# A change to a kernel

A Trainium2 kernel in raw Bass. Each change is traced through the code before it is run; then its result is given, and at the end why.

## The inputs

From the reference program:

~~~python
kernel_name = 'mk_prb_d1_jaxref_r2_206248'
_drawn_inputs = setup_inputs
def setup_inputs(seed: int=0):
    np.random.seed(seed)
    _w = jnp.asarray
    def _L0_attn_setup():
        import jax, jax.numpy as jnp
        import numpy as np
        B, L, E, H = (4, 2048, 512, 16)
        D = E // H
        EPS = 0.0001
        key = jax.random.key(seed)
        k1, k2, k3 = jax.random.split(key, 3)
        x = jax.random.normal(k1, (B, L, E), dtype=jnp.float32)
        W_qkv = jax.random.normal(k2, (E, 3 * E), dtype=jnp.float32) * (1.0 / np.sqrt(E))
        b_qkv = jnp.zeros((3 * E,), dtype=jnp.float32)
        W_out = jax.random.normal(k3, (E, E), dtype=jnp.float32) * (1.0 / np.sqrt(E))
        b_out = jnp.zeros((E,), dtype=jnp.float32)
        return {'x': x, 'W_qkv': W_qkv, 'b_qkv': b_qkv, 'W_out': W_out, 'b_out': b_out}
    _L0_attn_in = _L0_attn_setup()
    def _L0_ffn_setup():
        import jax, jax.numpy as jnp
        import numpy as np
        N_EXPERT_CAPACITY = 2
        key = jax.random.key(seed)
        k1, k2, k3, k4 = jax.random.split(key, 4)
        B, S, D, E, F = (8, 512, 512, 8, 1024)
        x = jax.random.normal(k1, (B, S, D), dtype=jnp.float32)
        choice_w = jax.random.uniform(k2, (E, D), dtype=jnp.float32, minval=-1.0, maxval=1.0) * (1.0 / np.sqrt(D))
        w1 = jax.random.uniform(k3, (E, D, F), dtype=jnp.float32, minval=-1.0, maxval=1.0) * (1.0 / np.sqrt(D))
        w2 = jax.random.uniform(k4, (E, F, D), dtype=jnp.float32, minval=-1.0, maxval=1.0) * (1.0 / np.sqrt(F))
        return {'x': x, 'choice_w': choice_w, 'w1': w1, 'w2': w2}
    _L0_ffn_in = _L0_ffn_setup()
    _d = {'L0_attn_x': _L0_attn_in['x'], 'L0_attn_W_qkv': _L0_attn_in['W_qkv'], 'L0_attn_b_qkv': _L0_attn_in['b_qkv'], 'L0_attn_W_out': _L0_attn_in['W_out'], 'L0_attn_b_out': _L0_attn_in['b_out'], 'L0_ffn_choice_w': _L0_ffn_in['choice_w'], 'L0_ffn_w1': _L0_ffn_in['w1'], 'L0_ffn_w2': _L0_ffn_in['w2']}
    _x0 = _d['L0_attn_x']
    _d['L0_attn_x'] = jax.random.normal(jax.random.fold_in(jax.random.key(seed), 1), (2, 4096, 512), dtype=_x0.dtype)
    del _x0
    return _d
def setup_inputs(seed=0):
    import zlib
    import numpy as np
    out = dict(_drawn_inputs(seed))
    spreads = {'L0_attn_b_qkv': (0.0, 0.1), 'L0_attn_b_out': (0.0, 0.1)}
    factors = {}
    for name, (base, spread) in spreads.items():
        noise = np.random.default_rng([zlib.crc32(name.encode()), seed]).standard_normal(out[name].shape)
        drawn = base * np.exp(spread * noise) if base else spread * noise
        out[name] = jnp.asarray(drawn.astype(out[name].dtype))
    for name, factor in factors.items():
        out[name] = (out[name] * factor).astype(out[name].dtype)
    return out
~~~

## The kernel

This version passes the check below. Parts that the changes do not touch are left out, as marked.

~~~python
from contextlib import ExitStack
import numpy as np
import concourse.bass as bass
from concourse import mybir
ALU = mybir.AluOpType
ACT = mybir.ActivationFunctionType
AX = mybir.AxisListType
F32 = mybir.dt.float32
F32R = mybir.dt.float32r
BF16 = mybir.dt.bfloat16
I32 = mybir.dt.int32
P = 128
B, L, D = 2, 4096, 512
H, HD = 16, 32
E, F = 8, 1024
CAP = L * 2 // E
KD = D // P
G = KD
HPG = P // HD
KF = F // P
BLK = 512
TPB = BLK // P
NBLK = L // BLK
NT = L // P
ROW = D + E
LN_EPS = 1e-5
NORM_EPS = 1e-4
UNITS = B * CAP // BLK
HALVES = CAP // BLK
# ... lines 30 to 36 stand in the diff
XN_TILES = B * NBLK * TPB
RES = 2
BASE = BLK
ROUTE = BITS + 4
C_IDENT, C_BLOCK, C_LOWER, C_IOTA, C_COS, C_SIN, C_EIGHT, C_TILE, C_PCOL, C_HEAD, C_END = np.cumsum(
    [0, P, P, P, P, NT, NT, 8, NT, 1, HPG]).tolist()
def constants():
# ... lines 44 to 57 left out
    bits = np.zeros((P, 2 * NT), np.int32)
# ... lines 59 to 61 left out
class Steps:
    def __init__(self, eng, sem):
        self.eng, self.sem, self.base, self.n, self.outer = eng, sem, 0, 0, []
    def did(self, ins):
        ins.then_inc(self.sem, 1)
        self.n += 1
    def wait(self):
        self.eng.wait_ge(self.sem, self.base + self.n)
    def enter(self, turn, per_turn):
        self.outer.append((self.base, self.n, per_turn))
        self.base, self.n = self.base + self.n + turn * per_turn, 0
    def leave(self, turns):
        base, n, per_turn = self.outer.pop()
        assert self.n == per_turn, f"{self.n} steps in a body of {per_turn}"
        self.base, self.n = base, n + turns * per_turn
def build(nc, x, w_qkv, b_qkv, w_out, b_out, choice_w, w1, w2, consts, bits, out, scratch):
    xf = x.rearrange("b l d -> (b l) d")
    of = out.rearrange("b l d -> (b l) d")
# ... lines 80 to 82 left out
    pieces, eights = cells.rearrange("(n c) -> n c", c=P), cells.rearrange("(n c) -> n c", c=E)
    with ExitStack() as ctx:
        def sem(name):
            return ctx.enter_context(nc.semaphore(name))
        def keep(name, shape, dt=F32):
            return ctx.enter_context(nc.sbuf_tensor(name, shape, dt))
        ps = ctx.enter_context(nc.psum_tensor("ps", [P, 8, 512], F32))
        con = keep("con", [P, C_END])
        bit = keep("bit", [P, 2 * NT], I32)
# ... lines 92 to 101 left out
        which = keep("which", [P, 1])
# ... lines 103 to 106 left out
        ident = con[:, C_IDENT:C_BLOCK]
        same_block = con[:, C_BLOCK:C_LOWER]
        earlier = con[:, C_LOWER:C_IOTA]
        with ExitStack() as early:
            def sb(name, shape, dt=F32):
                return early.enter_context(nc.sbuf_tensor(name, shape, dt))
# ... lines 113 to 115 left out
            wo_hi = sb("wo_hi", [P, KD, D], F32R)
            wo_lo = sb("wo_lo", [P, KD, D], F32R)
# ... lines 118 to 120 left out
            bk = sb("bk", [P, D])
            bv = sb("bv", [P, D])
# ... lines 123 to 126 left out
            work = sb("work", [P, 2, G, 132])
            xo = sb("xo", [P, 2 + RES, D])
            bo = sb("bo", [P, D])
            bq = sb("bq", [P, KD])
            logit = sb("logit", [P, NT, E])
# ... lines 132 to 141 stand in the diff
            thr = sb("thr", [P, 2], I32)
            cand = sb("cand", [P, 2], I32)
# ... lines 144 to 146 left out
        probE = route[:, 0, :].rearrange("p (e t) -> p e t", e=E)
        probT, mark = (route[:, i, :].rearrange("p (h c) -> p h c", h=2) for i in (1, 2))
        xT_raw = route[:, 0:2, :].rearrange("p a (k c) -> p (a k) c", c=P)
        x_half = (xo[:, 2:4, :], xo[:, 0:2, :])
        by_pe = {0: 0, 1: 1, NBLK: 2, NBLK + 1: 3}
# ... lines 152 to 157 stand in the diff
            return qT[:, part, L // 2:].rearrange("p (k d) -> p k d", k=KD)
        def q_part(pair, par):
            return pair[:, 1, :, :, :].rearrange("p g t c -> p (g t c)")[:, par * D:(par + 1) * D].rearrange(
                "p (g c) -> p g c", g=G)
        with ExitStack() as late:
            def sb(name, shape, dt=F32):
                return late.enter_context(nc.sbuf_tensor(name, shape, dt))
# ... lines 165 to 173 left out
            rows = sb("rows", [P, TPB, KD, P])
# ... lines 175 to 182 left out
        with ExitStack() as between:
            def sb(name, shape, dt=F32):
                return between.enter_context(nc.sbuf_tensor(name, shape, dt))
            sb("below_lists", [P, 2 * KD * (3 * D + E) + G * L + 2 * KD * D + KD * BLK])
# ... lines 187 to 194 stand in the diff
        xn_stored = [sem(f"xn_stored{s}") for s in range(2)]
        dve_steps = sem("dve_steps")
        wo_ready, wo_hi_ready = sem("wo_ready"), sem("wo_hi_ready")
        w_ready, w_hi_ready = sem("w_ready"), sem("w_hi_ready")
        var_ready, std_ready = sem("var_ready"), sem("std_ready")
        tr_done, xT_hi_ready, xT_ready = sem("tr_done"), sem("xT_hi_ready"), sem("xT_ready")
        mm_done, lg_read = sem("mm_done"), sem("lg_read")
        k_read, v_read = sem("k_read"), sem("v_read")
        q_read = sem("q_read")
        k_hi_ready, k_ready, vv_ready = sem("k_hi_ready"), sem("k_ready"), sem("vv_ready")
        kv_zero, kv_done = sem("kv_zero"), sem("kv_done")
        sums_ready = sem("sums_ready")
        q_hi_ready, q_ready, ctx_done = sem("q_hi_ready"), sem("q_ready"), sem("ctx_done")
        sin_ready, o_raw, o_ready = sem("sin_ready"), sem("o_raw"), sem("o_ready")
        otr_done, oT_hi_ready, oT_ready = sem("otr_done"), sem("oT_hi_ready"), sem("oT_ready")
        out_done, fin = sem("out_done"), sem("fin")
        base_in, base_ready = [sem(f"base_in{s}") for s in range(2)], sem("base_ready")
        out_stored = [sem(f"out_stored{s}") for s in range(RES)]
        soft_sub, soft_exp, prob_ready, prob_stored = sem("soft_sub"), sem("soft_exp"), sem("prob_ready"), sem("prob_stored")
# ... lines 214 to 231 left out
        def _(sp):
# ... lines 233 to 236 left out
            def store_normed(j, s):
                sp.wait_ge(xn_ready, j * TPB + (2 * s + 2))
                sp.dma_start(normed[bass.ds(j * BLK + 2 * s * P, 2 * P), :].rearrange("(t p) d -> p t d", p=P),
                             x_half[s]).then_inc(xn_stored[s], 16)
# ... lines 241 to 243 left out
            def load_pieces(j, s):
                for i in range(HPG):
                    sp.dma_start(
                        xn[i * HD:(i + 1) * HD, 2 * s:2 * s + 2, :].rearrange("r t (a c) -> r (t a) c", c=P),
                        normed[bass.ds(j * BLK + 2 * s * P, 2 * P), i * P:(i + 1) * P].rearrange(
                            "(t r) c -> r t c", r=HD)).then_inc(pieces_in[s], 16)
            def load_weights(part):
                if part == O:
                    sp.dma_start(raw_weights(part), w_out.rearrange("(k p) d -> p k d", p=P)).then_inc(w_in[part], 16)
                    return
                for i in range(HPG):
                    sp.dma_start(raw_weights(part)[i * HD:(i + 1) * HD, :, :],
                                 w_qkv[i * P:(i + 1) * P, part * D:(part + 1) * D].rearrange("(k j) d -> j k d", j=HD)
# ... lines 257 to 280 stand in the diff
                                 w1[bass.ds(e, 1), i * P:(i + 1) * P, :].rearrange("e (k p) f -> p (e k) f", p=HD)
                                 ).then_inc(w1_in, 16)
            def load_w2(e):
                sp.dma_start(w2_raw[:, :, :], w2[bass.ds(e, 1), :, :].rearrange("e (k p) d -> p (e k) d", p=P)
                             ).then_inc(w2_in, 16)
            for b in range(B):
                def next_x(j, s):
                    sp.wait_ge(xn_stored[s], j * 16)
                    load_x(j, s)
                def next_pieces(j, s):
                    sp.wait_ge(xn_stored[s], (j + 1) * 16)
                    apart(sp)
                    sp.wait_ge(xT_ready, (j - 1) * TPB + 2 * s + 2)
# ... lines 294 to 323 left out
                if b == B - 1:
                    sp.wait_ge(mm_done, AHEAD + B * NBLK * 12)
                    load_w1(0)
                    sp.wait_ge(q_ready, B * NT)
                    load_w2(0)
            with sp.Fori(0, E) as e:
                nxt_e = (e + 1) % E
                sp.wait_ge(w1_ready, (e + 1) * KF)
                load_w1(nxt_e)
                sp.wait_ge(w2_ready, (e + 1) * KF)
                load_w2(nxt_e)
            sp.wait_ge(w1_in, HPG * 16 * (E + 1))
            sp.wait_ge(w2_in, 16 * (E + 1))
            for s in range(2):
                sp.wait_ge(xn_stored[s], 16 * B * NBLK)
            for s in range(RES):
                sp.wait_ge(out_stored[s], 16 * B * NT // RES)
            sp.wait_ge(prob_stored, DMA_AHEAD + 16 * B)
            for b in range(B):
                sp.wait_ge(added[b], 16 * E * SLOT_TILES)
# ... lines 344 to 357 stand in the diff
                    rows[:, tt, a, :], None, pieces[:, :],
                    bass.IndirectOffsetOnAxis(ap=idx_row[:, b, tile, a:a + 1], axis=0)).then_inc(rows_in[tt], 16)
            def gather_gain(unit, tt):
                col = unit * TPB + tt
                nc.gpsimd.indirect_dma_start(gain[:, unit % 2, tt, :], None, eights[:, :],
                                             bass.IndirectOffsetOnAxis(ap=idx_gain[:, col:col + 1], axis=0)
                                             ).then_inc(gain_in[unit % 2], 16)
# ... lines 365 to 450 left out
        def _(act):
            def sqrt(j, s):
                act.wait_ge(var_ready, j * 2 + s + 1)
                nc.scalar.activation(std[:, :], var1[:, :], ACT.Sqrt).then_inc(std_ready, 1)
            def turned_hi(j, t, matmuls, bank=7):
                act.wait_ge(tr_done, by_pe[j] * TPB + t + 1)
                if matmuls is not None:
                    act.wait_ge(mm_done, AHEAD + matmuls)
                nc.scalar.copy(xT_hi[:, :, t * P:(t + 1) * P],
                               ps[:, bank, :].rearrange("p (k c) -> p k c", k=KD)).then_inc(xT_hi_ready, 1)
# ... lines 461 to 470 left out
            def first_unit(t):
                if t == 10:
                    act.wait_ge(w1_in, HPG * 16)
# ... lines 474 to 479 left out
            def q_weights(m):
                sl = slice(m * P, (m + 1) * P)
                nc.scalar.copy(wq_hi[:, :, sl], raw_weights(Q)[:, :, sl]).then_inc(w_hi_ready, 1)
            act.wait_ge(w_in[Q], HPG * 16)
            q_weights(0)
            turned_hi(0, 0, None, 4)
            turned_hi(0, 1, None, 5)
            act.wait_ge(ch_turned, 1)
            nc.scalar.copy(wq_hi[:, :, 3 * D:3 * D + E], ch).then_inc(ch_hi_ready, 1)
            q_weights(1)
            turned_hi(0, 2, None, 6)
# ... lines 491 to 499 stand in the diff
                    act.wait_ge(mm_done, AHEAD + n * 12 + products)
                    nc.scalar.activation(qT[:, m, bass.ds(i * BLK, BLK)], ps[:, bank, :], ACT.Relu,
                                         bias=bq[:, m:m + 1]).then_inc(q_read, 1)
                def k_high(n, t):
                    act.wait_ge(k_read, AHEAD + n * TPB + t + 1)
                    act.wait_ge(kv_done, AHEAD + n * TPB + max(t - 1, 0))
                    nc.scalar.activation(k_hi[:, t % 2, :], kf, ACT.Relu).then_inc(k_hi_ready, 1)
                def block(i):
                    n = b * NBLK + i
                    sqrt(n + 1, 0)
                    q_out(n, i, 0, 5, 1)
                    q_out(n, i, 1, 6, 2)
                    q_out(n, i, 2, 5, 3)
# ... lines 513 to 533 stand in the diff
                q_out(n_last, NBLK - 1, 0, 5, 1)
                for t in range(TPB):
                    if b < B - 1 and t < 2:
                        sqrt(n_last + 1, t)
                    k_high(n_last, t)
# ... lines 539 to 546 left out
                def step(t, ring):
# ... lines 548 to 553 left out
                    if t < NT:
                        act.wait_ge(ctx_done, b * NT + t + 1)
                        act.wait_ge(o_raw, AHEAD + b * NT + t)
                        nc.scalar.activation(work[:, 0, :, :], ps[:, 0:4, 132:264], ACT.Copy,
                                             scale=con[:, bass.ds(C_SIN + t, 1)]).then_inc(sin_ready, 1)
# ... lines 559 to 567 left out
                    elif t == NT:
                        for tt in range(TPB):
                            turned_hi(n_last + 1, tt, None, tt)
                    if t == 2:
                        act.wait_ge(xn_stored[1], 16 * min((b + 1) * NBLK + 1, B * NBLK))
                    if t >= 2:
                        held, uses = (t - 2) % RES, b * (NT // RES) + (t - 2) // RES
                        act.wait_ge(out_done, AHEAD + b * NT + t - 1)
                        if uses > 0:
# ... lines 577 to 583 stand in the diff
                        act.wait_ge(up_done, n * KF + m + 1)
                        act.wait_ge(h_ready, AHEAD + n * KF + max(m - 1, 0))
                        nc.scalar.activation(hf[:, m % 2, :], ps[:, m % 2, :], ACT.Silu).then_inc(silu_done, 1)
# ... lines 587 to 597 left out
                    for tt in range(TPB):
# ... lines 599 to 605 left out
                        if u == UNITS - 1:
                            if tt == 0:
                                act.wait_ge(w1_in, (e + 2) * (HPG * 16))
# ... lines 609 to 611 left out
        def _(dve):
            me = Steps(dve, dve_steps)
            def norm_stats(j, s):
                src = x_half[s]
                dve.wait_ge(x_in[s], (j + 1) * 16)
                for tt in range(2):
                    me.did(nc.vector.bn_stats(stats[:, tt, :], src[:, tt, :]))
# ... lines 619 to 639 stand in the diff
                        dve.wait_ge(tr_done, turn * TPB - 2 + 2 * s)
# ... lines 641 to 654 stand in the diff
                nc.vector.transpose(
                    xT_raw.rearrange("p k (a r) -> p a k r", a=HPG),
                    xn[:, t, :].rearrange("p (a k j) -> p a k j", a=HPG, k=KD)).then_inc(pieces_turned, 1)
            def pieces_lo(j, t):
                dve.wait_ge(xT_hi_ready, j * TPB + t + 1)
                sl = slice(t * P, (t + 1) * P)
                nc.vector.tensor_tensor(xT_lo[:, :, sl], xT_raw, xT_hi[:, :, sl].bitcast(F32),
                                        ALU.subtract).then_inc(xT_ready, 1)
            def turned_lo(j, t, bank=7):
                dve.wait_ge(xT_hi_ready, j * TPB + t + 1)
                sl = slice(t * P, (t + 1) * P)
                nc.vector.tensor_tensor(xT_lo[:, :, sl], ps[:, bank, :].rearrange("p (k c) -> p k c", k=KD),
                                        xT_hi[:, :, sl].bitcast(F32), ALU.subtract).then_inc(xT_ready, 1)
# ... lines 668 to 687 left out
            def list_tail(b, turn, copies, bank=4):
# ... lines 689 to 693 left out
                nc.vector.tensor_tensor(idx_quad[:, :, :],
                                        idx_v[:, :].rearrange("p (a t) -> p a t", a=1).to_broadcast([P, HPG, 8]),
                                        con[:, C_HEAD:C_END].rearrange("p (a t) -> p a t", t=1).to_broadcast([P, HPG, 8]),
                                        ALU.mult).then_inc(idx_known, 1)
# ... lines 698 to 702 left out
            def list_rows(b, turn, bank=4):
                dve.wait_ge(idx_spread, turn + 1)
                nc.vector.tensor_scalar(idx_row[:, b, :, :].rearrange("p t a -> p a t"),
                                        ps[:, bank, 32:64].rearrange("p (a t) -> p a t", a=HPG), float(KD), which[:, :],
                                        ALU.mult, ALU.add).then_inc(idx_ready, 1)
            def w1_low(m, ready):
                dve.wait_ge(w1_hi_ready, ready)
                sl = slice(m * P, (m + 1) * P)
                nc.vector.tensor_tensor(w1_lo[:, :, sl], w1_raw[:, :, sl], w1_hi[:, :, sl].bitcast(F32),
# ... lines 712 to 718 stand in the diff
                                    ).then_inc(rows_turned, 1)
            def rows_lo(unit, tt):
                dve.wait_ge(xi_hi_ready, unit * TPB + tt + 1)
                sl = slice(tt * P, (tt + 1) * P)
                nc.vector.tensor_tensor(xi_lo[:, :, sl], rowsT[:, tt % 2, :, :],
                                        xi_hi[:, :, sl].bitcast(F32), ALU.subtract).then_inc(xi_ready, 1)
# ... lines 725 to 736 left out
            def first_unit(t):
                if t in (17, 21, 25, 29):
                    rows_turn(0, (t - 17) // 4)
                elif t in (19, 23, 27, 31):
# ... lines 741 to 748 stand in the diff
                nc.vector.tensor_tensor(wq_lo[:, :, sl], raw_weights(Q)[:, :, sl], wq_hi[:, :, sl].bitcast(F32),
                                        ALU.subtract).then_inc(w_ready, 1)
            q_weights(0)
            turned_lo(0, 0, 4)
            turned_lo(0, 1, 5)
            dve.wait_ge(ch_hi_ready, 1)
            nc.vector.tensor_tensor(wq_lo[:, :, 3 * D:3 * D + E], ch, wq_hi[:, :, 3 * D:3 * D + E].bitcast(F32),
                                    ALU.subtract)
            q_weights(1)
# ... lines 758 to 771 stand in the diff
                me.did(nc.vector.tensor_reduce(fold[:, 0, :], ident.rearrange("p (a r) -> p r a", a=HPG), AX.X, ALU.add))
                me.wait()
                for i in range(1, HPG):
# ... lines 775 to 781 stand in the diff
                me.wait()
                apart(dve)
                def v_out(n, tile, t, products):
                    par = t % 2
                    dve.wait_ge(mm_done, AHEAD + n * 12 + products)
                    nc.vector.tensor_tensor(vf[:, :, 0:P].rearrange("p (a g) c -> p a g c", a=2),
                                            ps[:, 5:7, 0:HALF].rearrange("p a (g c) -> p a g c", c=P),
                                            bv[:, :].rearrange("p (a g c) -> p a g c", a=2, c=P),
                                            ALU.add).then_inc(v_read, 1)
                    nc.vector.tensor_copy(logit[:, bass.ds(tile, 1), :].rearrange("p t e -> p (t e)"),
                                          ps[:, 6, HALF:HALF + E]).then_inc(lg_read, 1)
                    dve.wait_ge(v_read, AHEAD + n * TPB + t + 1)
                    v = vf[:, :, 0:VW]
                    for trig, c in ((0, C_COS), (1, C_SIN)):
                        me.did(nc.vector.tensor_scalar(vv_hi[:, par, :, trig, 0:VW], v,
                                                       con[:, bass.ds(c + tile, 1)], None, ALU.mult))
                    me.wait()
                    for trig, c in ((0, C_COS), (1, C_SIN)):
                        last = nc.vector.scalar_tensor_tensor(
                            vv_lo[:, par, :, trig, 0:VW], v, con[:, bass.ds(c + tile, 1)],
                            vv_hi[:, par, :, trig, 0:VW].bitcast(F32), ALU.mult, ALU.subtract)
                    last.then_inc(vv_ready, 1)
                def k_out(n, t, products):
                    dve.wait_ge(mm_done, AHEAD + n * 12 + products)
                    nc.vector.tensor_tensor(kf, ps[:, 4, :], bk[:, :], ALU.add).then_inc(k_read, 1)
                def k_low(n, t):
                    par = t % 2
# ... lines 809 to 825 stand in the diff
                    me.enter(turn, N_BLOCK)
                    n = b * NBLK + turn + 1
                    for s in range(2):
# ... lines 829 to 838 stand in the diff
                    norm_half(n_last + 1, 0, 2)
                for t in range(TPB):
                    v_out(n_last, (NBLK - 1) * TPB + t, t, 2 * t + 2)
                    k_out(n_last, t, 2 * t + 3)
                    k_low(n_last, t)
# ... lines 844 to 847 left out
                def softmax_start():
                    me.did(nc.vector.tensor_reduce(top[:, :], logit[:, :, :], AX.X, ALU.max))
                    me.wait()
                    nc.vector.tensor_tensor(logit[:, :, :], logit[:, :, :],
                                            top[:, :].rearrange("p (t e) -> p t e", e=1).to_broadcast([P, NT, E]),
                                            ALU.subtract).then_inc(soft_sub, 1)
# ... lines 854 to 887 left out
                def count(s):
# ... lines 889 to 891 left out
                    for h in range(2):
                        last = nc.vector.tensor_scalar(mark[:, h, :], probT[:, h, :], cand[:, h:h + 1].bitcast(F32),
# ... lines 894 to 904 left out
                def rank_marks():
                    for h in range(2):
# ... lines 907 to 909 left out
                        last = nc.vector.tensor_scalar(equal[:, h, :], probT[:, h, :], t_h, None, ALU.is_equal, ALU.add,
# ... lines 911 to 960 left out
                def step(t, ring):
# ... lines 962 to 977 left out
                    if t < NT:
# ... lines 979 to 982 left out
                        me.wait()
                        o4 = o[:, :, 0:P].rearrange("p g (h c) -> p g h c", h=HPG)
                        r4 = rden[:, :, :].rearrange("p g (h c) -> p g h c", c=1).to_broadcast([P, G, HPG, HD])
                        nc.vector.tensor_tensor(o4, o4, r4, ALU.mult).then_inc(o_ready, 1)
# ... lines 987 to 992 left out
                    if t == NT + 1 and b < B - 1:
                        for tt in range(TPB):
                            turned_lo(n_last + 1, tt, tt)
                    if b == B - 1:
                        first_marks(t)
                        first_unit(t)
                stage2_steps(step)
# ... lines 1000 to 1007 stand in the diff
                    of_e = e + 1 if of_b == 0 else e
                    for m in range(KF):
# ... lines 1010 to 1013 left out
                        me.wait()
                        nc.vector.tensor_tensor(h_lo[:, m, :], hf[:, m % 2, :], h_hi[:, m, :].bitcast(F32),
                                                ALU.subtract).then_inc(h_ready, 1)
                        if u == 0:
                            dve.wait_ge(w2_hi_ready, e * KF + m + 1)
                            nc.vector.tensor_tensor(w2_lo[:, m, :], w2_raw[:, m, :], w2_hi[:, m, :].bitcast(F32),
                                                    ALU.subtract).then_inc(w2_ready, 1)
# ... lines 1021 to 1028 left out
                    for tt in range(TPB):
# ... lines 1030 to 1032 left out
                        if made and tt == 1:
                            list_rows(of_b, turn)
# ... lines 1035 to 1041 stand in the diff
                (a_hi, a_lo), (b_hi, b_lo) = lhs, rhs
                nc.tensor.matmul(dst, a_hi, b_hi, start=start, stop=False, skip_group_check=True)
                nc.tensor.matmul(dst, a_hi, b_lo, start=False, stop=False, skip_group_check=True)
                return nc.tensor.matmul(dst, a_lo, b_hi, start=False, stop=stop, skip_group_check=True)
            def pair(ab, *where):
                return tuple(a[where] for a in ab)
            xT, wq, wo = (xT_hi, xT_lo), (wq_hi, wq_lo), (wo_hi, wo_lo)
            al = slice(None)
            def turn_x(j, t, bank=7):
                pe.wait_ge(xp_ready, by_pe[j] * TPB + (t + 1))
                if bank == 7 and j > 0:
                    pe.wait_ge(xT_ready, j * TPB + t)
                for k in range(KD):
                    last = nc.tensor.transpose(ps[:, bank, k * P:(k + 1) * P], xn[:, t, k * P:(k + 1) * P], ident)
                last.then_inc(tr_done, 1)
            def make_list(turn, c):
                if c == 0:
                    pe.wait_ge(fin, AHEAD + B * NT)
                    pe.wait_ge(idx_ready, AHEAD + turn)
                pe.wait_ge(list_dve, turn * 4 + (c + 1))
                for j in range(8):
                    last = nc.tensor.matmul(ps[:, 4, 16:32], one_lo[:, c % 2, j, :], pay[:, c * 8 + j, :],
                                            start=(c == 0 and j == 0), stop=(c == 3 and j == 7),
                                            skip_group_check=True)
                last.then_inc(list_pe, 1)
            def spread(turn, bank=4):
                pe.wait_ge(idx_known, turn + 1)
# ... lines 1069 to 1071 left out
            def first_list(t):
                if t == 8:
                    pe.wait_ge(list_dve, 4)
                    for j in range(NT):
                        last = nc.tensor.matmul(ps[:, 7, 16:32], first_lo[:, j // 8, j % 8, :], first_pay[:, j, :],
                                                start=j == 0, stop=j == NT - 1, skip_group_check=True)
# ... lines 1078 to 1090 stand in the diff
            for b in range(B):
                def q_half(m, bank, half):
                    cols = slice(half * HALF, (half + 1) * HALF)
                    for k in range(KD):
                        last = product(ps[:, bank, cols], pair(wq, al, k, slice(m * P, (m + 1) * P)),
                                       pair(xT, al, k, cols), k == 0, k == KD - 1)
                    if half == 1:
                        last.then_inc(mm_done, 1)
                def q_rest(m, bank):
                    for k in range(KD):
                        last = product(ps[:, bank, :], pair(wq, al, k, slice(m * P, (m + 1) * P)),
                                       pair(xT, al, k, al), k == 0, k == KD - 1)
                    last.then_inc(mm_done, 1)
                def v_of(t):
                    tok = slice(t * P, (t + 1) * P)
                    for bank, cols in ((5, slice(2 * D, 2 * D + HALF)), (6, slice(2 * D + HALF, 3 * D + E))):
                        for k in range(KD):
                            last = product(ps[:, bank, 0:cols.stop - cols.start], pair(xT, al, k, tok),
                                           pair(wq, al, k, cols), k == 0, k == KD - 1)
                    last.then_inc(mm_done, 1)
                def k_of(t):
                    tok = slice(t * P, (t + 1) * P)
                    for k in range(KD):
                        last = product(ps[:, 4, :], pair(xT, al, k, tok), pair(wq, al, k, slice(D, 2 * D)),
                                       k == 0, k == KD - 1)
                    last.then_inc(mm_done, 1)
                def kv(n, t):
# ... lines 1118 to 1120 left out
                    for g in range(G):
                        cols = slice(g * P, (g + 1) * P)
                        last = product(ps[:, g, 0:2 * VW].rearrange("p (a c) -> p a c", a=2),
# ... lines 1124 to 1132 left out
                def block(n, first):
# ... lines 1134 to 1146 left out
                    for t in range(TPB):
                        if t == 0:
                            if first:
                                pe.wait_ge(w_ready, KD + 1)
                            pe.wait_ge(q_read, AHEAD + n * KD + 3)
                        else:
# ... lines 1153 to 1160 stand in the diff
                            pe.wait_ge(q_read, AHEAD + n * KD + 4)
# ... lines 1162 to 1169 stand in the diff
                    pe.wait_ge(v_read, AHEAD + (n + 1) * TPB)
                    q_half(0, 5, 0)
                    kv(n, TPB - 1)
                block(b * NBLK, True)
                with pe.Fori(1, NBLK - 1) as i:
# ... lines 1175 to 1197 left out
                def step(t, ring):
                    par = ring % 2
                    if t < NT:
# ... lines 1201 to 1203 left out
                        for g in range(G):
                            last = product(ps[:, g, 0:264].rearrange("p (a c) -> p a c", a=2), (qh[:, g, :], ql[:, g, :]),
                                           (sum_hi[:, g, :, :], sum_lo[:, g, :, :]), True, True)
                        last.then_inc(ctx_done, 1)
                    if t == 0:
                        exchange(0)
                        for h in range(2):
                            last = nc.tensor.transpose(ps[:, 7, h * P:(h + 1) * P],
# ... lines 1212 to 1226 left out
                    if t >= 1 and not (t > NT):
# ... lines 1228 to 1233 left out
                        for g in range(G):
                            last = nc.tensor.transpose(ps[:, 6, g * P:(g + 1) * P], work[:, 1, g, 0:P], ident)
# ... lines 1236 to 1240 left out
                    if t >= 2:
# ... lines 1242 to 1246 left out
                        for k in range(KD):
                            last = product(ps[:, 5 - par, :], pair((k_hi, k_lo), al, par, slice(k * P, (k + 1) * P)),
                                           pair(wo, al, k, al), k == 0, k == KD - 1)
                        last.then_inc(out_done, 1)
# ... lines 1251 to 1254 left out
                    if t == NT + 1:
                        exchange(BITS + 3)
# ... lines 1257 to 1263 stand in the diff
                    pe.wait_ge(xT_ready, (n_last + 1) * TPB + TPB)
                    pe.wait_ge(fin, AHEAD + (b + 1) * NT - 1)
            xi, w1s, w2s, hs = (xi_hi, xi_lo), (w1_hi, w1_lo), (w2_hi, w2_lo), (h_hi, h_lo)
            with pe.Fori(0, E) as e:
                for u in range(UNITS):
                    n = e * UNITS + u
                    pe.wait_ge(xi_ready, (n + 1) * TPB)
                    for m in range(KF):
# ... lines 1272 to 1274 left out
                        for k in range(KD):
                            last = product(ps[:, m % 2, :], pair(w1s, al, k, slice(m * P, (m + 1) * P)),
                                           pair(xi, al, k, al), k == 0, k == KD - 1)
                        last.then_inc(up_done, 1)
                        if u % HALVES == 0 and m >= 4:
                            make_list(e * B + (u // HALVES + 1), m - 4)
                    for tt in range(TPB):
                        pe.wait_ge(y_ready, AHEAD + n * TPB + max(tt - 1, 0))
                        for k in range(KF):
# ... lines 1284 to 1287 left out
                            last = product(ps[:, 2 + tt % 2, :], pair(hs, al, k, slice(tt * P, (tt + 1) * P)),
# ... lines 1289 to 1294 left out
def kernel(**inputs):
# ... lines 1296 to 1299 left out
    table, bits = constants()
# ... lines 1301 to 1308 left out
~~~

## The check

Each version is built for the chip and then run in the instruction-level simulator with its race detector on. The run must end, and the outputs must be finite and agree with the reference within bounds. A version can fail by a data race, a semaphore race, a deadlock, NaN or inf, wrong values, a read of memory that it has not written, or a refusal by the build. The simulator fills memory that was never written with NaN and refuses most reads of bytes that still belong to an earlier tile. The race detector takes semaphore waits and drains, with what follows from them, as order. Queue order serves between TensorE's matmuls and transposes, except in the row-tile case below; on another engine it does not order a compute instruction's write after an earlier compute instruction's read, whatever the distance. It also counts as data races, when nothing orders them, two engines on one PSUM bank and 32-partition quadrant, reads included; two matmuls from different row tiles of one tiling mode into one bank and quadrant; and two Pool instructions in which different Q7 cores both read or both write the same 16 partitions, the cores being counted from each operand's start partition. A wait on an engine's compute instruction covers its earlier compute instructions. Most reads of SBUF or PSUM bytes last written under another tensor's name are refused, padding included.

## Change 1, to the kernel above

~~~diff
--- before.py
+++ after.py
@@ -30,7 +30,7 @@
 SLOT_TILES = CAP // P
 BITS = 30
 VW = P + 2
-CON_LOADS = 4
+CON_LOADS = 3
 HALF = D // 2
 Q, K, V, O = range(4)
 AHEAD, DMA_AHEAD = 1, 16
@@ -132,10 +132,10 @@
             prob = sb("prob", [P, NT, E])
             route = sb("route", [P, 3, 2 * P])
             stats = sb("stats", [P, 2, 6])
-            mv = sb("mv", [P, 2, 2])
+            mv = sb("mv", [P, 2, 2, 2])
             var1 = sb("var1", [P, 2])
             std = sb("std", [P, 2])
-            rstd = sb("rstd", [P, 2])
+            rstd = sb("rstd", [P, 2, 2])
             newt = sb("newt", [P, 2])
             rden = sb("rden", [P, G, HPG])
             top = sb("top", [P, NT])
@@ -152,6 +152,7 @@
         kf = work[:, 0, :, :].rearrange("p g c -> p (g c)")[:, 0:D]
         vf = work[:, 1, :, :]
         ch_rows = kf[0:E, :]
+        ch_perm = work[0:E, 1, :, :].rearrange("p g c -> p (g c)")[:, 0:D]
         ch = ps[:, 3, 512 - KD * E:].rearrange("p (k e) -> p k e", k=KD)
         sum_hi, sum_lo = vv_hi[:, 0, :, :, :], vv_lo[:, 0, :, :, :]
         def raw_weights(part):
@@ -187,8 +188,9 @@
             first_lo = sb("first_lo", [P, 4, 8, P], BF16)
             first_hi = sb("first_hi", [P, NT, 8], BF16)
             first_pay = sb("first_pay", [P, NT, 16], BF16)
-        table_in, con_in = sem("table_in"), sem("con_in")
+        ident_in, table_in, bits_in, con_in, bo_in = sem("ident_in"), sem("table_in"), sem("bits_in"), sem("con_in"), sem("bo_in")
         w_in = [sem(f"w{part}_in") for part in "qkvo"]
+        ch_perm_ready = sem("ch_perm_ready")
         ch_in, ch_turned, ch_hi_ready = sem("ch_in"), sem("ch_turned"), sem("ch_hi_ready")
         x_in, xn_ready = [sem(f"x_in{s}") for s in range(2)], sem("xn_ready")
         xp_ready, pieces_in, pieces_turned = sem("xp_ready"), [sem(f"pieces_in{s}") for s in range(2)], sem("pieces_turned")
@@ -257,24 +259,21 @@
                                  ).then_inc(w_in[part], 16)
             load_x(0, 0)
             load_x(0, 1)
-            sp.dma_start(con[:, :], consts).then_inc(table_in, 16)
-            sp.dma_start(bit[:, :], bits).then_inc(table_in, 16)
+            sp.dma_start(ident, consts[:, C_IDENT:C_BLOCK]).then_inc(ident_in, 16)
+            sp.dma_start(ch_rows, choice_w[:, :]).then_inc(ch_in, 16)
             load_weights(Q)
-            with nc.allow_non_contiguous_dma("router rows in the order of the pieces"):
-                for k in range(KD):
-                    sp.dma_start(ch_rows[:, k * P:(k + 1) * P].rearrange("e (i j) -> e i j", j=HD),
-                                 choice_w.rearrange("e (i k j) -> e k i j", i=HPG, k=KD)[:, k, :, :]
-                                 ).then_inc(ch_in, 16)
+            sp.dma_start(con[:, C_BLOCK:C_END], consts[:, C_BLOCK:C_END]).then_inc(table_in, 16)
             load_weights(V)
             with nc.allow_non_contiguous_dma("small transposed load"):
                 sp.dma_start(bq[:, :], b_qkv[0:D].rearrange("(m p) -> p m", p=P)).then_inc(con_in, 16)
-            for n, dst in ((1, bk), (2, bv)):
+            for n, dst in ((2, bv), (1, bk)):
                 sp.dma_start(dst[:, :], b_qkv[n * D:(n + 1) * D].rearrange("(a d) -> a d", a=1).to_broadcast([P, D])
                              ).then_inc(con_in, 16)
-            sp.dma_start(bo[:, :], b_out.rearrange("(a d) -> a d", a=1).to_broadcast([P, D])).then_inc(con_in, 16)
             load_weights(K)
             store_normed(0, 0)
             store_normed(0, 1)
+            sp.dma_start(bit[:, :], bits).then_inc(bits_in, 16)
+            sp.dma_start(bo[:, :], b_out.rearrange("(a d) -> a d", a=1).to_broadcast([P, D])).then_inc(bo_in, 16)
             def load_w1(e):
                 for i in range(HPG):
                     sp.dma_start(w1_raw[i * HD:(i + 1) * HD, :, :],
@@ -344,14 +343,19 @@
         @block.gpsimd
         def _(pool):
             nc.gpsimd.memset(zero[:, :], 0.0)
-            pool.wait_ge(table_in, 2 * 16)
+            pool.wait_ge(ch_in, 16)
+            nc.gpsimd.tensor_copy(ch_perm.rearrange("e (k i j) -> e i k j", k=KD, i=HPG),
+                                  ch_rows.rearrange("e (i k j) -> e i k j", k=KD, i=HPG)).then_inc(ch_perm_ready, 1)
+            pool.wait_ge(table_in, 16)
             nc.gpsimd.tensor_copy(iota_bf[:, :], con[:, C_IOTA:C_COS]).then_inc(kv_zero, 1)
             pool.wait_ge(w_in[O], 16)
-            nc.gpsimd.tensor_copy(wo_hi[:, :, :], raw_weights(O)).then_inc(wo_hi_ready, 1)
-            pool.wait_ge(wo_hi_ready, 1)
-            nc.gpsimd.tensor_tensor(wo_lo[:, :, :], raw_weights(O), wo_hi[:, :, :].bitcast(F32), ALU.subtract
-                                    ).then_inc(wo_ready, 1)
-            pool.wait_ge(con_in, CON_LOADS * 16)
+            for k in range(KD):
+                nc.gpsimd.tensor_copy(wo_hi[:, k, :], raw_weights(O)[:, k, :]).then_inc(wo_hi_ready, 1)
+            for k in range(KD):
+                pool.wait_ge(wo_hi_ready, k + 1)
+                nc.gpsimd.tensor_tensor(wo_lo[:, k, :], raw_weights(O)[:, k, :], wo_hi[:, k, :].bitcast(F32), ALU.subtract
+                                        ).then_inc(wo_ready, 1)
+            pool.wait_ge(bo_in, 16)
             def gather_piece(unit, tt, a):
                 b, tile = unit // HALVES, unit % HALVES * TPB + tt
                 nc.gpsimd.indirect_dma_start(
@@ -491,9 +495,10 @@
             turned_hi(0, 3, None, 7)
             q_weights(2)
             q_weights(3)
-            for part in (V, K):
+            def kv_weights(part):
                 act.wait_ge(w_in[part], HPG * 16)
                 nc.scalar.copy(wq_hi[:, :, part * D:(part + 1) * D], raw_weights(part)).then_inc(w_hi_ready, 1)
+            kv_weights(V)
             act.wait_ge(con_in, CON_LOADS * 16)
             for b in range(B):
                 def q_out(n, i, m, bank, products):
@@ -513,21 +518,27 @@
                     sqrt(n + 1, 1)
                     q_out(n, i, 3, 4, 4)
                     for t in range(TPB):
+                        k_high(n, t)
                         pieces_hi(b * (NBLK - 2) + i - 1, t)
-                        k_high(n, t)
                 def first_block(n):
                     q_out(n, 0, 0, 5, 1)
                     q_out(n, 0, 1, 6, 2)
+                    if n == 0:
+                        kv_weights(K)
                     q_out(n, 0, 2, 5, 3)
                     q_out(n, 0, 3, 4, 4)
                     sqrt(n + 1, 0)
-                    for t in range(TPB):
-                        turned_hi(n + 1, t, n * 12 + (2 * t + 6))
-                        k_high(n, t)
-                        if t == 0:
-                            sqrt(n + 1, 1)
+                    k_high(n, 0)
+                    sqrt(n + 1, 1)
+                    k_high(n, 1)
+                    turned_hi(n + 1, 0, n * 12 + 6)
+                    k_high(n, 2)
+                    turned_hi(n + 1, 1, n * 12 + 8)
+                    turned_hi(n + 1, 2, n * 12 + 10)
+                    k_high(n, 3)
+                    turned_hi(n + 1, 3, n * 12 + 12)
                 first_block(b * NBLK)
-                act.wait_ge(wo_ready, 1)
+                act.wait_ge(wo_ready, KD)
                 with act.Fori(1, NBLK - 1) as i:
                     block(i)
                 n_last = (b + 1) * NBLK - 1
@@ -577,7 +588,7 @@
                             act.wait_ge(out_stored[held], uses * 16)
                         nc.scalar.copy(xo[:, held, :], ps[:, 5 - par, :]).then_inc(fin, 1)
                 stage2_steps(step)
-            with act.Fori(0, E) as e:
+            for e in range(E):
                 for u in range(UNITS):
                     n = e * UNITS + u
                     for m in range(KF):
@@ -619,21 +630,26 @@
                 me.wait()
                 apart(dve)
                 for tt in range(2):
-                    me.did(nc.vector.bn_aggr(mv[:, tt, :], stats[:, tt, :]))
-                me.wait()
-                nc.vector.tensor_scalar(var1[:, :], mv[:, :, 1], LN_EPS, None, ALU.add).then_inc(var_ready, 1)
-            def norm_rows(j, s, turn=None):
+                    me.did(nc.vector.bn_aggr(mv[:, s, tt, :], stats[:, tt, :]))
+                me.wait()
+                nc.vector.tensor_scalar(var1[:, :], mv[:, s, :, 1], LN_EPS, None, ALU.add).then_inc(var_ready, 1)
+            def norm_store(s):
+                src = x_half[s]
+                for tt in range(2):
+                    nc.vector.tensor_scalar(src[:, tt, :], src[:, tt, :], mv[:, s, tt, 0:1], rstd[:, s, tt:tt + 1],
+                                            ALU.subtract, ALU.mult).then_inc(xn_ready, 1)
+            def norm_rows(j, s, turn=None, store=True):
                 src = x_half[s]
                 dve.wait_ge(std_ready, j * 2 + s + 1)
-                me.did(nc.vector.reciprocal(rstd[:, :], std[:, :]))
-                me.wait()
-                me.did(nc.vector.tensor_tensor(newt[:, :], rstd[:, :], rstd[:, :], ALU.mult))
+                me.did(nc.vector.reciprocal(rstd[:, s, :], std[:, :]))
+                me.wait()
+                me.did(nc.vector.tensor_tensor(newt[:, :], rstd[:, s, :], rstd[:, s, :], ALU.mult))
                 me.wait()
                 me.did(nc.vector.tensor_tensor(newt[:, :], newt[:, :], var1[:, :], ALU.mult))
                 me.wait()
                 me.did(nc.vector.tensor_scalar(newt[:, :], newt[:, :], -0.5, 1.5, ALU.mult, ALU.add))
                 me.wait()
-                me.did(nc.vector.tensor_tensor(rstd[:, :], rstd[:, :], newt[:, :], ALU.mult))
+                me.did(nc.vector.tensor_tensor(rstd[:, s, :], rstd[:, s, :], newt[:, :], ALU.mult))
                 me.wait()
                 if turn is not None:
                     if turn > 0:
@@ -641,14 +657,13 @@
                     for tt in range(2):
                         nc.vector.tensor_scalar(
                             xn[:, 2 * s + tt, :].rearrange("p (k i j) -> p i k j", k=KD, i=HPG),
-                            src[:, tt, :].rearrange("p (i k j) -> p i k j", k=KD, i=HPG), mv[:, tt, 0:1],
-                            rstd[:, tt:tt + 1], ALU.subtract, ALU.mult).then_inc(xp_ready, 1)
-                for tt in range(2):
-                    nc.vector.tensor_scalar(src[:, tt, :], src[:, tt, :], mv[:, tt, 0:1], rstd[:, tt:tt + 1],
-                                            ALU.subtract, ALU.mult).then_inc(xn_ready, 1)
-            def norm_half(j, s, turn=None):
+                            src[:, tt, :].rearrange("p (i k j) -> p i k j", k=KD, i=HPG), mv[:, s, tt, 0:1],
+                            rstd[:, s, tt:tt + 1], ALU.subtract, ALU.mult).then_inc(xp_ready, 1)
+                if store:
+                    norm_store(s)
+            def norm_half(j, s, turn=None, store=True):
                 norm_stats(j, s)
-                norm_rows(j, s, turn)
+                norm_rows(j, s, turn, store)
             def turn_pieces(n, turns, t):
                 dve.wait_ge(pieces_in[t // 2], (turns + 1) * (HPG * 16))
                 dve.wait_ge(mm_done, AHEAD + n * 12 + (2 * t + 6))
@@ -712,7 +727,7 @@
                                         ALU.subtract).then_inc(w1_ready, 1)
             def rows_turn(unit, tt):
                 dve.wait_ge(rows_in[tt], (unit + 1) * 64)
-                if tt >= 2 or not isinstance(unit, int):
+                if tt >= 2 or unit > 0:
                     dve.wait_ge(xi_ready, unit * TPB + tt - 1)
                 nc.vector.transpose(rowsT[:, tt % 2, :, :].rearrange("p k (a r) -> p a k r", a=HPG),
                                     rows[:, tt, :, :].rearrange("p a (k j) -> p a k j", k=KD)
@@ -741,8 +756,8 @@
                     rows_lo(0, (t - 19) // 4)
                 elif t in (24, 26, 28, 30):
                     w1_low((t - 24) // 2, (t - 24) // 2 + 1)
-            norm_half(0, 0, 0)
-            norm_half(0, 1, 0)
+            norm_half(0, 0, 0, False)
+            norm_half(0, 1, 0, False)
             def q_weights(m):
                 dve.wait_ge(w_hi_ready, m + 1)
                 sl = slice(m * P, (m + 1) * P)
@@ -758,14 +773,16 @@
             turned_lo(0, 2, 6)
             turned_lo(0, 3, 7)
             q_weights(2)
+            norm_store(0)
             q_weights(3)
+            norm_store(1)
             for step, part in enumerate((V, K)):
                 dve.wait_ge(w_hi_ready, KD + step + 1)
                 hi, lo = (a[:, :, part * D:(part + 1) * D] for a in (wq_hi, wq_lo))
                 nc.vector.tensor_tensor(lo[:, :, :], raw_weights(part), hi[:, :, :].bitcast(F32), ALU.subtract
                                         ).then_inc(w_ready, 1)
             def small_tables():
-                dve.wait_ge(table_in, 2 * 16)
+                dve.wait_ge(bits_in, 16)
                 me.did(nc.vector.tensor_tensor(quad[:, :], con[:, C_HEAD:C_END], con[:, C_EIGHT:C_EIGHT + HPG], ALU.mult))
                 me.wait()
                 me.did(nc.vector.tensor_reduce(which[:, :], quad[:, :], AX.X, ALU.add))
@@ -775,7 +792,8 @@
                     me.did(nc.vector.tensor_copy(fold[:, i, :], fold[:, 0, :]))
                 nc.vector.memset(rank_lo[:, :, E:E + 1, :], -1.0)
                 nc.vector.memset(rank_hi[:, :, E:E + 1, :], -1.0)
-            N_BLOCK, N_EXPERT = 2 * 9 + 2 * TPB, 42
+            N_BLOCK = 2 * 9 + 2 * TPB
+            dve.wait_ge(table_in, 16)
             for b in range(B):
                 me.did(nc.vector.memset(vf[:, :, P:P + 1], 1.0))
                 me.did(nc.vector.memset(vf[:, :, P + 1:VW], 0.0))
@@ -809,17 +827,18 @@
                     dve.wait_ge(k_hi_ready, n * TPB + t + 1)
                     nc.vector.scalar_tensor_tensor(k_lo[:, par, :], kf, 0.0, k_hi[:, par, :].bitcast(F32),
                                                    ALU.max, ALU.subtract).then_inc(k_ready, 1)
-                def tile_out(n, i, t):
-                    v_out(n, i * TPB + t, t, 2 * t + 5)
-                    k_out(n, t, 2 * t + 6)
-                    turned_lo(n + 1, t)
-                    k_low(n, t)
                 n_first = b * NBLK
                 norm_half(n_first + 1, 0, 2 * b + 1)
-                tile_out(n_first, 0, 0)
-                norm_half(n_first + 1, 1, 2 * b + 1)
-                for t in range(1, TPB):
-                    tile_out(n_first, 0, t)
+                for t in range(TPB):
+                    if t == TPB - 1:
+                        turned_lo(n_first + 1, t - 1)
+                    v_out(n_first, t, t, 2 * t + 5)
+                    k_out(n_first, t, 2 * t + 6)
+                    if t >= 1:
+                        turned_lo(n_first + 1, t if t == TPB - 1 else t - 1)
+                    k_low(n_first, t)
+                    if t == 0:
+                        norm_half(n_first + 1, 1, 2 * b + 1)
                 if b == 0:
                     small_tables()
                 with dve.Fori(0, NBLK - 2) as turn:
@@ -829,10 +848,10 @@
                         norm_half(n + 1, s)
                     for t in range(TPB):
                         v_out(n, (turn + 1) * TPB + t, t, 2 * t + 5)
+                        k_out(n, t, 2 * t + 6)
                         turn_pieces(n, b * (NBLK - 2) + turn, t)
-                        k_out(n, t, 2 * t + 6)
+                        k_low(n, t)
                         pieces_lo(n + 1, t)
-                        k_low(n, t)
                     me.leave(NBLK - 2)
                 n_last = (b + 1) * NBLK - 1
                 if b < B - 1:
@@ -1000,8 +1019,7 @@
                 rank_split()
             for m in range(4, KF):
                 w1_low(m, m + 1)
-            with dve.Fori(0, E) as e:
-                me.enter(e, N_EXPERT)
+            for e in range(E):
                 for u in range(UNITS):
                     n = e * UNITS + u
                     made, of_b, turn = u % HALVES == 0, (u // HALVES + 1) % B, e * B + (u // HALVES + 1)
@@ -1035,7 +1053,6 @@
                         if u == UNITS - 1:
                             for m in (2 * tt, 2 * tt + 1):
                                 w1_low(m, e * KF + (KF + m + 1))
-                me.leave(E)
         @block.tensor
         def _(pe):
             def product(dst, lhs, rhs, start, stop):
@@ -1078,13 +1095,13 @@
                     last.then_inc(list_pe, 4)
                 elif t == 10:
                     spread(0, 7)
-            pe.wait_ge(table_in, 2 * 16)
+            pe.wait_ge(ident_in, 16)
             for t in range(TPB):
                 turn_x(0, t, 4 + t)
                 if t == 1:
-                    pe.wait_ge(ch_in, KD * 16)
+                    pe.wait_ge(ch_perm_ready, 1)
                     for k in range(KD):
-                        last = nc.tensor.transpose(ch[:, k, :], ch_rows[:, k * P:(k + 1) * P], ident[0:E, 0:E])
+                        last = nc.tensor.transpose(ch[:, k, :], ch_perm[:, k * P:(k + 1) * P], ident[0:E, 0:E])
                     last.then_inc(ch_turned, 1)
             pe.wait_ge(w_ready, 1)
             pe.wait_ge(xT_ready, 2)
@@ -1153,8 +1170,8 @@
                             pe.wait_ge(v_read, AHEAD + n * TPB + t)
                             pe.wait_ge(lg_read, AHEAD + n * TPB + t)
                         v_of(t)
-                        if first and t in (0, TPB - 1):
-                            turn_x(n + 1, t)
+                        if first and t == TPB - 1:
+                            turn_x(n + 1, t - 1)
                         if t == 0:
                             if first:
                                 pe.wait_ge(w_ready, KD + 2)
@@ -1162,8 +1179,8 @@
                         else:
                             pe.wait_ge(k_read, AHEAD + n * TPB + t)
                         k_of(t)
-                        if first and t in (1, 2):
-                            turn_x(n + 1, t)
+                        if first and t >= 1:
+                            turn_x(n + 1, t if t == TPB - 1 else t - 1)
                         if t >= 1:
                             kv(n, t - 1)
                     pe.wait_ge(xT_ready, (n + 1) * TPB + 2)
@@ -1257,7 +1274,7 @@
                         for h in range(2):
                             last = nc.tensor.transpose(ps[:, 7, h * P:(h + 1) * P], mark[:, h, :], ident)
                         last.then_inc(route_pe, 1)
-                pe.wait_ge(wo_ready, 1)
+                pe.wait_ge(wo_ready, KD)
                 pe.wait_ge(sums_ready, b + 1)
                 stage2_steps(step)
                 if b < B - 1:
~~~

### Trace

1. Inventory, in diff order.
 - `CON_LOADS` goes 4→3.
 - `mv` becomes [P,2,2,2] and `rstd` [P,2,2], indexed by half s.
 - New view `ch_perm` on `work[0:E, 1]`. New semaphores `ident_in`, `bits_in`, `bo_in`, `ch_perm_ready`.
 - SP: the constants are split into ident and rest; `choice_w` loads plainly; `bit` and `bo` move behind the first stores.
 - Pool: permutes the router rows; splits `wo_hi`/`wo_lo` by k, so `wo_ready` reaches KD.
 - ACT: the K weights move into `first_block(0)`; `k_high`, `turned_hi` and `pieces_hi` are reordered; the expert loop is unrolled.
 - DVE: `norm_store` is split off and deferred for block 0; `rows_turn` condition; `small_tables` waits `bits_in`; a `table_in` wait precedes the batch loop; tile order; expert loop unrolled.
 - PE: `ident_in`, `ch_perm_ready`, shifted `turn_x`, `wo_ready` KD.

2. Load counts. `con_in` receives bq, bv and bk: 3×16 = 48 = `CON_LOADS * 16`. `bo` has `bo_in` 16, `bit` has `bits_in` 16, ident 16, the rest of `con` 16. Every printed wait asks for the full sum of its semaphore, for these loads, so partial DMA counts cannot satisfy one early. Does DVE still see `bv` and `bk`? ACT waits `con_in` before any `q_out`; PE waits `pe.wait_ge(q_read, AHEAD + n * KD + 3)` before `v_of(0)`; DVE waits that `mm_done`. Ordered. The reader of `bo` lies in left-out code; the printed Pool wait on `bo_in` replaces the old one there.

3. Constants. PE's first transposes read only `ident`, covered by `ident_in`. DVE reads COS/SIN in `v_out` after `dve.wait_ge(table_in, 16)`. `small_tables` reads `con` behind that same wait and then takes `bits_in`. Pool waits `table_in` for iota. ACT's `C_SIN` read follows `ctx_done`, a PE result downstream of DVE's `vv_ready`. The two DMAs into `con` write disjoint columns.

4. `ch_perm`. DMA writes `ch_rows` (`work[0:8,0]`, 512 floats); Pool waits `ch_in` 16 and copies [8,4,4,32]. Destination (k i j) viewed as i k j takes source (i k j), so `ch_perm[k,i,j] = ch_rows[i,k,j]`, the same order the four removed DMAs produced. PE waits `ch_perm_ready` 1, carried by the copy itself. Operands are SBUF, starting at partition 0, so each Q7 core keeps its partitions. Could DVE's `memset(vf[:, :, P:P + 1], 1.0)` hit it first? Flat column 128 is inside. But DVE has passed `ch_hi_ready`, which follows `ch_turned`, which follows the transposes. The later `kf` write over `ch_rows` is behind the same chain.

5. Deferred stores. `norm_half(0, s, 0, False)` leaves raw x in `x_half[s]`, with `mv[:, s]` and `rstd[:, s]` kept separately; before the change half 1 would have overwritten them. `norm_store(0)` after `q_weights(2)` makes `xn_ready` 2, `norm_store(1)` makes 4; SP waits 2 then 4. The in-place write follows the earlier read of `src` through `turned_lo`, which depends on `xp_ready` via `tr_done`. Does block 1's `bn_aggr` into `mv[:, 0]` outrun `norm_store`'s read? `norm_stats` first does `bn_stats`, then `me.wait()`, and that wait covers earlier DVE instructions. `rstd` is written later still. Shapes: `mv[:, s, :, 1]` is [P,2], as is `var1`.
 SP is blocked in `store_normed(0, 1)` until DVE's `q_weights(3)`, which needs x, `ident`, the router rows and the Q weights, all already issued; no cycle.

6. K weights. ACT does `kv_weights(V)` (`w_hi_ready` 5), `q_out` 0 and 1, then K (6). DVE finishes V low and stalls on 6. PE's Q products need Q weights and xT, both delivered before the stall; the printed `w_ready` waits ask KD+1 before `v_of(0)` and KD+2 before `k_of(0)`. PE lines 1134 to 1146 are not shown. Raw K lies at `qT[..., L // 2:]`, while block 0 writes columns 0–511, so it survives.

7. First block, run by hand. Products: q 1–4, v0=5, k0=6, v1=7, k1=8, v2=9, k2=10, v3=11, k3=12.
 - t=0: `k_out0` raises `k_read`, ACT `k_high0`, DVE `k_low0`, then `norm_half(n+1,1)`; ACT's next item is exactly `sqrt(n+1,1)`.
 - t=1: PE v1, k1, `turn_x` 0. DVE `k_out1`, then `turned_lo` 0 waits ACT, which does `k_high1` (kv_done offset 0), then `turned_hi` 0 at 6. `k_low1` follows. PE `kv(0)` has its inputs.
 - t=2: PE v2, k2, `turn_x` 1 needing xT_ready offset 1, supplied by `turned_lo` 0. ACT `k_high2` needs kv(0), done; `turned_hi` 1 at 8.
 - t=3: PE v3, `turn_x` 2 needing offset 2. DVE starts with `turned_lo` 2, ACT `turned_hi` 2 at 10. Then `v_out3`, PE k3, `turn_x` 3 needing offset 3; ACT `k_high3` needs kv(1), then `turned_hi` 3 at 12; DVE `turned_lo` 3 and `k_low3`.
 No engine waits on a later item of another. Tile t of xT is overwritten only after product 6+2t, its last reader.

8. Bank 7. Each `turn_x(n+1,t)` waits `pe.wait_ge(xT_ready, j * TPB + t)`, hence DVE's read of the preceding tile, which itself followed ACT's read through `xT_hi_ready`. PE, ACT and DVE never share the bank unordered.

9. Middle blocks. DVE: v_out, k_out, turn_pieces, k_low, pieces_lo. ACT: k_high, pieces_hi. `turn_pieces` increments before `k_low` waits, and `k_high` needs only `k_read` and an older `kv`. Is `xT_raw` rewritten too soon? `pieces_lo(t-1)` waited `xT_hi_ready`, so ACT's read is over; DVE's own read is covered by `me.wait()` in `v_out(t)`. That same wait protects `kf` between `k_low(t)` and `k_out(t+1)`. `vf` is protected by `k_low`, whose `k_hi_ready` follows `k_read`, issued after the `vv_lo` reads. Steps per body stay 2·9 + 2·4 = 26.

10. Output weights. Pool's k-th subtraction waits `wo_hi_ready` k+1; ACT and PE wait `wo_ready` 4. ACT therefore cannot overwrite raw O in `qT[:, 3]` until all four pieces are consumed.

11. Unrolled experts. `me` now counts on in Python with its base unchanged, giving the same values as `e * 42` offsets. `e` from 0 to 7 feeds the same wait formulas. `rows_turn` with `unit > 0` waits on every unit but 0, as `isinstance` did. At e=7, `of_e` reaches 8; the printed `rank_lo[:, :, E:E + 1, :]` shows a ninth entry there. Lines 1010–1034 are partly hidden and not judged.

12. Weighing. Growth is 24 bytes per partition before padding; the total cannot be formed. The riskiest new access is DVE's write of `vf` over `ch_perm`, closed by `dve.wait_ge(ch_hi_ready, 1)`; the riskiest ordering is the shifted `turn_x` chain, which step 7 walks to its end without a cycle. No fault was met, so a pass is the forecast.

Verdict before the run: it passes the check (chance of passing: 86 in 100).

### Result

The version passed the check. It also gave the right result on a Trainium2 chip.

## Why change 1 passed

A near version failed with a semaphore race:

~~~text
SemaphoreRace: SP (I-95) increments semaphore 101:table_in from 16 to 32 and is not ordered after Pool (I-422)'s wait for it >= 16, which can be met by SP (I-79) (incremented it to 16) and also by this update: on hardware the wait may pass after either.
~~~

From that version to this one:

~~~diff
--- before.py
+++ after.py
@@ -189,5 +189,5 @@
             first_hi = sb("first_hi", [P, NT, 8], BF16)
             first_pay = sb("first_pay", [P, NT, 16], BF16)
-        ident_in, table_in, con_in, bo_in = sem("ident_in"), sem("table_in"), sem("con_in"), sem("bo_in")
+        ident_in, table_in, bits_in, con_in, bo_in = sem("ident_in"), sem("table_in"), sem("bits_in"), sem("con_in"), sem("bo_in")
         w_in = [sem(f"w{part}_in") for part in "qkvo"]
         ch_perm_ready = sem("ch_perm_ready")
@@ -273,5 +273,5 @@
             store_normed(0, 0)
             store_normed(0, 1)
-            sp.dma_start(bit[:, :], bits).then_inc(table_in, 16)
+            sp.dma_start(bit[:, :], bits).then_inc(bits_in, 16)
             sp.dma_start(bo[:, :], b_out.rearrange("(a d) -> a d", a=1).to_broadcast([P, D])).then_inc(bo_in, 16)
             def load_w1(e):
@@ -783,5 +783,5 @@
                                         ).then_inc(w_ready, 1)
             def small_tables():
-                dve.wait_ge(table_in, 2 * 16)
+                dve.wait_ge(bits_in, 16)
                 me.did(nc.vector.tensor_tensor(quad[:, :], con[:, C_HEAD:C_END], con[:, C_EIGHT:C_EIGHT + HPG], ALU.mult))
                 me.wait()
~~~

The place where it could most easily have broken is the split of the constant loads. The change adds early waits for the `con` columns alone: Pool's `pool.wait_ge(table_in, 16)` and DVE's `dve.wait_ge(table_in, 16)`. The `bit` load moves behind the two `store_normed` calls and counts on its own semaphore: `sp.dma_start(bit[:, :], bits).then_inc(bits_in, 16)`. So `table_in` has one increment of 16, and a wait for 16 can be met by that load only. `small_tables` takes `dve.wait_ge(bits_in, 16)`, behind DVE's `table_in` wait.

In the near version the `bit` load still raised `table_in`. The removed line of the diff above shows it, and the message reports the second increment: SP (I-95) takes it "from 16 to 32" and "is not ordered after Pool (I-422)'s wait for it >= 16", which I-79 or I-95 could meet. Two loads in flight shared one semaphore while a wait asked for half the total, and the second load's increment was ordered neither after that wait nor after the first load's increment. The rule is the message's; the Trainium skill's DMA page supports it, giving one semaphore per in-flight slot because a later DMA's early completions can fill the count. The kernel before the change also had both loads on `table_in`, but its printed waits asked for `2 * 16`, the full sum.

The simulator run and the chip run of this version both succeeded.

The trace in hindsight. The forecast was right. Step 2 decided it: "Every printed wait asks for the full sum of its semaphore" is the condition that the near version broke, and step 3 lists the `table_in` and `bits_in` waits. The last step named other places as riskiest, the `vf` write over `ch_perm` and the `turn_x` chain; the near run points to the constant loads instead. Recounting finds a false sentence in step 3: `small_tables` takes `dve.wait_ge(bits_in, 16)` as its first line, before it reads `con`, not after. The `ident` columns used for `fold` now come under `ident_in`, and DVE has them in order, for one, through PE's transposes, ACT's `xT_hi_ready` and its own `turned_lo`. The conclusion of the step still holds. Steps 2, 6 and 11 name the hidden lines that they touch, and step 11 leaves its own unjudged; steps 7 and 9 use the bodies of `kv` and `pieces_hi`, which are largely left out. The pass settles for the simulator that the shifted turns neither deadlock nor race, and that the unrolled expert loop's counts hold.

To carry over. When one group of DMA loads is split so that a consumer waits for only part of it, check that each partial wait has a semaphore that no other load raises, unless that increment is ordered after the wait or after the increments that the wait counts.
